# A change to a kernel

A Trainium2 kernel in Tile for eight cores. Each change is traced through the code before it is run; then its result is given, and at the end why.

## The inputs

From the reference program:

~~~python
kernel_name = 'mk_recurrent_d2_jaxref_r8_8caf19'
~~~

The reference program's inputs, by name, type and shape, before any split over the cores:

~~~text
L0_attn_x: bfloat16 [16, 256, 128]
L0_attn_W_w: bfloat16 [384, 128]
L0_attn_W_b: bfloat16 [384]
L0_attn_proj_w: bfloat16 [128, 128]
L0_attn_proj_b: bfloat16 [128]
L0_attn_ln_g: bfloat16 [128]
L0_attn_ln_b: bfloat16 [128]
L0_attn_rpb: bfloat16 [511, 16]
L0_ffn_gate_W: bfloat16 [128, 8]
L0_ffn_gate_b: bfloat16 [8]
L0_ffn_W1: bfloat16 [8, 128, 512]
L0_ffn_b1: bfloat16 [8, 512]
L0_ffn_W2: bfloat16 [8, 512, 128]
L0_ffn_b2: bfloat16 [8, 128]
L1_attn_W_Q: bfloat16 [128, 128]
L1_attn_W_K: bfloat16 [128, 128]
L1_attn_W_V: bfloat16 [128, 128]
L1_ffn_Wr: bfloat16 [128, 8]
L1_ffn_rb: bfloat16 [8]
L1_ffn_W1: bfloat16 [8, 128, 256]
L1_ffn_W2: bfloat16 [8, 256, 128]
L1_ffn_W3: bfloat16 [8, 128, 256]
L1_ffn_Ws1: bfloat16 [128, 256]
L1_ffn_Ws2: bfloat16 [256, 128]
L1_ffn_Ws3: bfloat16 [128, 256]
~~~

## The kernel

This version passes the check below. Parts that the changes do not touch are left out, as marked.

~~~python
import numpy as np
import ml_dtypes
from contextlib import ExitStack
import concourse.bass as bass
import concourse.tile as tile
from concourse import mybir
F32 = mybir.dt.float32
F16 = mybir.dt.float16
BF = mybir.dt.bfloat16
AF = mybir.ActivationFunctionType
ALU = mybir.AluOpType
AX = mybir.AxisListType
# ... lines 13 to 15 left out
def _constants():
    p = np.arange(128)
    ident = np.eye(128, dtype=np.float32)
    flip = np.eye(128, dtype=np.float32)[::-1].copy()
    upper = (p[:, None] <= p[None, :]).astype(np.float32)
    cb1 = np.concatenate([ident, flip, upper], axis=1).astype(ml_dtypes.bfloat16)
    n = PERM.astype(np.float64)
    decay = 0.9 ** np.abs(n[:, None] - n[None, :])
    decay = decay.reshape(2, 128, 256).transpose(1, 0, 2).reshape(128, 512).astype(ml_dtypes.bfloat16)
# ... lines 25 to 27 left out
    scale = scale_vec[None, :] ** power[:, None]
# ... lines 29 to 31 left out
    tabs = [np.cos(sinus) * scale, np.sin(sinus) * scale, np.cos(sinus) / scale, np.sin(sinus) / scale]
    tabs = np.concatenate([rep(a) for a in tabs], axis=1).astype(np.float16)
    iota = (np.arange(1024) + 1.0).astype(np.float16).reshape(1, 1024)
    masks = np.stack([((p % 32) // 8 == m) for m in range(4)], axis=1)
    prior = np.broadcast_to(np.arange(8, 0, -1), (128, 8))
    eoff = np.broadcast_to(128 * np.arange(8), (128, 8))
    scol = p[:, None] + 1 + 128 * np.arange(8)[None, :]
    cf = np.concatenate([masks, prior, eoff, scol], axis=1).astype(np.float32)
    blk = (np.arange(1024)[None, :] // 128 == np.arange(8)[:, None]).astype(ml_dtypes.bfloat16)
    return cb1, decay, tabs, iota, cf, blk
def kernel(tc, ins, outs):
    nc = tc.nc
    out = outs[0]
    ins = {k: v[tuple(slice(None) for _ in v.shape)] for k, v in ins.items()}
    consts = [nc.inline_tensor(a, name=n) for a, n in zip(_constants(), ("c_b", "c_decay", "c_tabs", "c_iota", "c_f", "c_blk"))]
    cb_d, decay_d, tabs_d, iota_d, cf_d, blk_d = consts
    with ExitStack() as st:
        st.enter_context(nc.allow_non_contiguous_dma(reason="small parameter loads"))
        st.enter_context(nc.allow_low_precision(reason="bf16 activations"))
        wp = st.enter_context(tc.tile_pool(name="weights", bufs=1))
        sp = st.enter_context(tc.tile_pool(name="work", bufs=2))
        dp = st.enter_context(tc.tile_pool(name="dram", bufs=1, space=bass.MemoryType.DRAM))
        pbig = st.enter_context(tc.tile_pool(name="pbig", bufs=2, space=bass.MemoryType.PSUM))
        pps = st.enter_context(tc.tile_pool(name="pps", bufs=4, space=bass.MemoryType.PSUM))
        def big():
            return pbig.tile([128, 1024], F32, name="big", tag="big")
        def ps(dt=F32):
            return pps.tile([128, 512 if dt == F32 else 1024], dt, name="ps", tag="ps")
        V, S, G, T = nc.vector, nc.scalar, nc.gpsimd, nc.tensor
        ld = nc.sync.dma_start
        sld = nc.scalar.dma_start
# ... lines 63 to 121 stand in the diff
            else:
                S.copy(out=dst, in_=src)
        def trans(dst, srcs, eng="v", perm=None):
            p = ps(BF)
            n = len(srcs)
            for i, s in enumerate(srcs):
                T.transpose(p[:, i * 128 : (i + 1) * 128], s, ident if perm is None else perm)
            evac(eng, dst, p[:, 0 : n * 128])
        def trans_nat(dst, srcs, eng, perm=None):
            p = ps(BF)
# ... lines 132 to 238 stand in the diff
                jj, mm = t // 2, t % 2
                for b2 in range(2):
                    for a in range(2):
                        r = slice(32 * (2 * jj + a), 32 * (2 * jj + a) + 32)
                        o = a * 512 + b2 * 256
                        T.matmul(s_ps[:, o : o + 256], lhsT=km[b][2 * mm + b2][r, 128:256], rhs=qT[b][r, :], start=True, stop=True)
                eb = EBv[:, jj, :, mm]
                pat = dict(a=2, b=2)
            else:
                jj = t - 4
                for m in range(4):
                    for a in range(2):
                        r = slice(32 * (2 * jj + a), 32 * (2 * jj + a) + 32)
                        o = a * 512 + m * 128
                        T.matmul(s_ps[:, o : o + 128], lhsT=km[b][m][r, 0:128], rhs=qT[b][r, 128:256], start=True, stop=True)
                eb = EB[:, 8 * jj : 8 * jj + 8, 0:128].rearrange("p (a b) q -> p a b q", a=2)
                pat = dict(a=2, b=4)
# ... lines 256 to 325 stand in the diff
        bps = ps()
        T.matmul(bps[0:1, 0:128], lhsT=wb3[:, 2:3], rhs=projT[:], start=True, stop=True)
# ... lines 328 to 335 stand in the diff
            y = ps()
            for i in range(2):
                sl = slice(i * 128, i * 128 + 128)
                T.matmul(y[:, sl], lhsT=oT[:].rearrange("d (p i) -> d i p", i=2)[:, i, :], rhs=projT[:], start=True, stop=False)
# ... lines 340 to 348 stand in the diff
            return sn
        def attention0(b):
            o_ps = pps.tile([128, 2, 16, 9], F32, name="o_ps", tag="ps")
            for h in range(16):
                j, m = h // 4, h % 4
                e0 = E0[b][(j // 2) * 2 + m // 2]
                o0 = (j % 2) * 512 + (m % 2) * 256
                e1 = E0[b][4 + j // 2]
                o1 = (j % 2) * 512 + m * 128
                T.matmul(o_ps[:, 0, h, :], lhsT=e0[:, o0 : o0 + 128], rhs=vs[b][:, 1, h, :], start=True, stop=True)
                T.matmul(o_ps[:, 1, h, :], lhsT=e0[:, o0 + 128 : o0 + 256], rhs=vs[b][:, 1, h, :], start=True, stop=False)
                T.matmul(o_ps[:, 1, h, :], lhsT=e1[:, o1 : o1 + 128], rhs=vs[b][:, 0, h, :], start=False, stop=True)
            rc = sp.tile([128, 2, 16], F32, name="rc", tag="rc")
            V.reciprocal(out=rc[:], in_=o_ps[:, :, :, 8])
            on = sp.tile([128, 2, 128], BF, name="on", tag="on")
            for i in range(2):
                V.tensor_mul(out=on[:, i, :].rearrange("p (h d) -> p h d", h=16), in0=o_ps[:, i, :, 0:8], in1=rc[:, i, :].rearrange("p (h o) -> p h o", o=1).broadcast_to([128, 16, 8]))
            cl = sp.tile([128, 2, 16], F32, name="cl", tag="cl")
            V.tensor_scalar(out=cl[:], in0=o_ps[:, :, :, 8], scalar1=1e-17, scalar2=1e35, op0=ALU.max, op1=ALU.min)
            V.tensor_tensor(out=fl[:, 32 * b : 32 * b + 32].rearrange("p (i h) -> p i h", i=2), in0=cl[:], in1=o_ps[:, :, :, 8], op=ALU.is_equal)
            return project0(xnT[b], on)
        def gate(fo_ap):
            th = sp.tile([128, 256], BF, name="th", tag="th")
            S.activation(out=th[:], in_=fo_ap, func=AF.Tanh, scale=0.5)
# ... lines 373 to 384 stand in the diff
                    T.matmul(slb[:, i * 128 : i * 128 + 128], lhsT=pob[:, k, i : i + 1].broadcast_to([128, 128]), rhs=ident, start=(k == 0), stop=(k == 1))
# ... lines 386 to 428 stand in the diff
        V.tensor_scalar(out=rg2[:], in0=rg[:], scalar1=-80.0, scalar2=30.0, op0=ALU.max, op1=ALU.min)
        V.tensor_tensor(out=rg2[:], in0=rg2[:], in1=rg[:], op=ALU.is_equal)
        V.tensor_mul(out=fl[0:16, 68:69], in0=rg2[:, 0:1], in1=rg2[:, 1:2])
        fps = ps()
        T.matmul(fps[0:1, 0:69], lhsT=ones[:, 0:1], rhs=fl[:], start=True, stop=True)
        fsum = wp.tile([1, 1], F32, name="fsum")
        V.reduce_sum(out=fsum[:], in_=fps[0:1, 0:69], axis=AX.X)
        flag = wp.tile([1, 1], mybir.dt.int32, name="flag")
        V.tensor_scalar(out=flag[:], in0=fsum[:], scalar1=8831.5, scalar2=None, op0=ALU.is_lt)
        fv = nc.values_load(flag[0:1, 0:1], min_val=0, max_val=1)
        def scaled(w_ap, tokens, dst, eng):
            dg = sp.tile([128, 8, 128], BF, name="dg", tag="dg")
            G.affine_select(
                out=dg[:], in_=w_ap.rearrange("p (e o) -> p e o", o=1).broadcast_to([128, 8, 128]),
                compare_op=ALU.is_equal, fill=0.0, base=0, pattern=[[0, 8], [-1, 128]], channel_multiplier=1,
            )
            for hf in range(2):
                p = ps()
                T.matmul(p[:], lhsT=tokens, rhs=dg[:, hf * 4 : hf * 4 + 4, :], start=True, stop=True)
                evac("v" if hf == eng else "s", dst[:, hf * 4 : hf * 4 + 4, :], p[:].rearrange("p (e t) -> p e t", e=4))
        def fallback():
# ... lines 450 to 452 left out
            for b in range(2):
                sl = slice(b * 256, b * 256 + 256)
# ... lines 455 to 459 left out
            with tc.For_i(0, 2) as bi:
# ... lines 461 to 517 left out
                for c in range(4):
                    hp = ps()
# ... lines 520 to 523 left out
                fo = ps()
                for i in range(2):
                    pr = un([128, 8, 128], BF, "pr")
                    for hf in range(2):
                        yp = ps()
# ... lines 529 to 538 left out
            for b in range(2):
                V.tensor_copy(out=x1[b][:].rearrange("p i d -> p (i d)"), in_=x1u[:, b * 256 : b * 256 + 256])
        with tc.If(fv > 0):
            fallback()
        wrot = wp.tile([128, 2, 128], BF, name="wrot")
        for i, w in enumerate((wq, wk)):
            src = w[:].rearrange("p (h two) -> p h two", two=2)
# ... lines 546 to 584 stand in the diff
                T.matmul(p[:, 0:256], lhsT=w[:], rhs=nT[:], start=True, stop=True)
                T.matmul(p[:, 256:512], lhsT=wrot[:, i, :], rhs=nT[:], start=True, stop=True)
                t = sp.tile([128, 512], BF, name="qkt", tag="qkt")
                V.tensor_mul(out=t[:], in0=p[:], in1=tab)
                r = sp.tile([128, 256], BF, name="qk", tag=f"qk{i}")
# ... lines 590 to 610 stand in the diff
            pT = sp.tile([128, 2, 256], BF, name="pT", tag="pT")
            trans(pT[:].rearrange("p a q -> p (a q)"), [pe[:, i, k * 128 : k * 128 + 128] for k in range(2) for i in range(2)], "v")
            op = ps()
            for i in range(2):
                for k2 in range(2):
                    T.matmul(op[:, i * 128 : i * 128 + 128], lhsT=pT[:, k2, i * 128 : i * 128 + 128], rhs=v[:, k2, :], start=(k2 == 0), stop=(k2 == 1))
            s1 = sp.tile([128, 2, 128], BF, name="s1", tag="s1t")
# ... lines 618 to 640 stand in the diff
                        T.matmul(ub[:, c * 256 : c * 256 + 256], lhsT=m1v[:, e, c, :], rhs=(xw[:, e, :] if e < 8 else nT[:]), start=True, stop=True)
                    hh = sp.tile([128, 2, 256], BF, name="hh", tag="hh", bufs=3)
                    o = (e - g0_) * 512
# ... lines 644 to 661 stand in the diff
            ov = out.rearrange("(r b) (p i) d -> b p r (i d)", b=2, i=2)
            for b in range(2):
# ... lines 664 to 666 left out
~~~

## The check

Each version is built for the chip and then run in the instruction-level simulator with its race detector on. The run must end, and the outputs must be finite and agree with the reference within bounds. A version can fail by a data race, a semaphore race, a deadlock, NaN or inf, wrong values, a read of memory that it has not written, or a refusal by the build. The simulator fills memory that was never written with NaN and refuses most reads of bytes that still belong to an earlier tile. Tile gives a tile its slot at its first write; tiles of one tag take their slots in the order in which the code first writes them, while other ready work may be reordered; a deadlock over slots is found when the kernel is built. The race detector takes semaphore waits and drains, with what follows from them, as order. Queue order serves between TensorE's matmuls and transposes, except in the row-tile case below; on another engine it does not order a compute instruction's write after an earlier compute instruction's read, whatever the distance. It also counts as data races, when nothing orders them, two engines on one PSUM bank and 32-partition quadrant, reads included; two matmuls from different row tiles of one tiling mode into one bank and quadrant; and two Pool instructions in which different Q7 cores both read or both write the same 16 partitions, the cores being counted from each operand's start partition. A wait on an engine's compute instruction covers its earlier compute instructions. Most reads of SBUF or PSUM bytes last written under another tensor's name are refused, padding included.

## Change 1, to the kernel above

~~~diff
--- before.py
+++ after.py
@@ -63,59 +63,79 @@
         gld = nc.gpsimd.dma_start
         x_d = ins["L0_attn_x"]
         xs = [wp.tile([128, 2, 128], BF, name=f"xs{b}") for b in range(2)]
-        ld(out=xs[0][:], in_=x_d[0].rearrange("(p i) d -> p i d", i=2))
-        ld(out=xs[1][:], in_=x_d[1].rearrange("(p i) d -> p i d", i=2))
         cb = wp.tile([128, 384], BF, name="cb")
-        sld(out=cb[:], in_=cb_d[:])
         ident, flip, upper = cb[:, 0:128], cb[:, 128:256], cb[:, 256:384]
         ww = wp.tile([128, 3, 128], BF, name="ww")
-        ld(out=ww[:], in_=ins["L0_attn_W_w"].rearrange("(s p) d -> p s d", p=128))
         rp = wp.tile([128, 2, 16], BF, name="rp")
-        sld(out=rp[:], in_=ins["L0_attn_rpb"][0:256, :].rearrange("(c p) h -> p c h", p=128))
         cf = wp.tile([128, 28], F32, name="cf")
-        sld(out=cf[:], in_=cf_d[:])
         hm, prior, eoff, scol = cf[:, 0:4], cf[:, 4:12], cf[:, 12:20], cf[:, 20:28]
         wb3 = wp.tile([128, 3], BF, name="wb3")
-        sld(out=wb3[:], in_=ins["L0_attn_W_b"].rearrange("(s p) -> p s", p=128))
         gw = wp.tile([128, 8], BF, name="gw")
-        sld(out=gw[:], in_=ins["L0_ffn_gate_W"])
-        def bcast_load(q, name, src, n):
-            t = wp.tile([128, n], BF, name=name)
-            q(out=t[:], in_=src.rearrange("(o d) -> o d", o=1).broadcast_to([128, n]))
-            return t
-        gb = bcast_load(sld, "gb", ins["L0_ffn_gate_b"], 8)
         iot = wp.tile([128, 1024], F16, name="iot")
-        ld(out=iot[:], in_=iota_d[:].broadcast_to([128, 1024]))
         pw = wp.tile([128, 128], BF, name="pw")
-        gld(out=pw[:], in_=ins["L0_attn_proj_w"])
         rowp = wp.tile([1, 128], BF, name="rowp")
-        gld(out=rowp[:], in_=ins["L0_attn_proj_b"].rearrange("(o d) -> o d", o=1))
         blk = wp.tile([128, 1024], BF, name="blk")
         b1 = wp.tile([128, 512], BF, name="b1")
         w1 = wp.tile([128, 8, 512], BF, name="w1")
         w2 = wp.tile([128, 8, 4, 128], BF, name="w2")
         b2 = wp.tile([128, 1024], BF, name="b2")
+        wq = wp.tile([128, 128], BF, name="wq")
+        wk = wp.tile([128, 128], BF, name="wk")
+        wv = wp.tile([128, 128], BF, name="wv")
+        wr = wp.tile([128, 8], BF, name="wr")
+        tabs = wp.tile([128, 1024], F16, name="tabs")
+        dec = wp.tile([128, 512], BF, name="dec")
+        m1 = wp.tile([128, 9, 256], BF, name="m1")
+        m3 = wp.tile([128, 9, 256], BF, name="m3")
+        m2 = wp.tile([128, 9, 2, 128], BF, name="m2")
+        EB = wp.tile([128, 16, 256], BF, name="EB")
+        erd = dp.tile([16, 384], BF, name="erd")
+        ER = wp.tile([16, 384], BF, name="ER")
+        qtab, ktab = tabs[:, 0:512], tabs[:, 512:1024]
+        decay = dec[:].rearrange("p (a k) -> p a k", a=2)
+        EBv = EB[:].rearrange("p (jj a mm b) q -> p jj a mm b q", jj=2, a=2, mm=2)
+        def bcast_load(q, name, src, n):
+            t = wp.tile([128, n], BF, name=name)
+            q(out=t[:], in_=src.rearrange("(o d) -> o d", o=1).broadcast_to([128, n]))
+            return t
+        MS = tc.manual_schedule
+        ET = mybir.EngineType
+        with MS(engines={ET.SP}):
+            ld(out=xs[0][:], in_=x_d[0].rearrange("(p i) d -> p i d", i=2))
+            ld(out=gw[:], in_=ins["L0_ffn_gate_W"])
+            ld(out=ww[:], in_=ins["L0_attn_W_w"].rearrange("(s p) d -> p s d", p=128))
+            ld(out=cf[:], in_=cf_d[:])
+            gb = bcast_load(ld, "gb", ins["L0_ffn_gate_b"], 8)
+        sld(out=xs[1][:], in_=x_d[1].rearrange("(p i) d -> p i d", i=2))
+        sld(out=cb[:], in_=cb_d[:])
+        sld(out=rp[:], in_=ins["L0_attn_rpb"][0:256, :].rearrange("(c p) h -> p c h", p=128))
+        sld(out=wb3[:], in_=ins["L0_attn_W_b"].rearrange("(s p) -> p s", p=128))
+        with MS(engines={ET.SP}):
+            ld(out=iot[:], in_=iota_d[:].broadcast_to([128, 1024]))
+            for e in range(0, 8, 4):
+                ld(out=w1[:, e : e + 4, :], in_=ins["L0_ffn_W1"][e : e + 4].rearrange("e d h -> d e h"))
         ones = wp.tile([128, 128], BF, name="ones")
         V.memset(ones[:], 1.0)
-        nhalf = wp.tile([128, 2], F32, name="nhalf")
+        fl = wp.tile([128, 69], BF, name="fl")
+        nhalf = wp.tile([128, 4], F32, name="nhalf")
         G.memset(nhalf[:], -0.5)
-        fl = wp.tile([128, 69], BF, name="fl")
-        G.memset(fl[:, 68:69], 1.0)
-        def stats(src, tag):
-            st6 = sp.tile([128, 2, 6], F32, name="st6", tag=tag + "6")
-            mv = sp.tile([128, 2, 2], F32, name="mv", tag=tag + "mv")
-            for i in range(2):
-                V.bn_stats(out=st6[:, i, :], in_=src[:, i, :])
-            for i in range(2):
+        def stats(srcs, tag):
+            n = len(srcs)
+            st6 = sp.tile([128, n, 6], F32, name="st6", tag=tag + "6")
+            mv = sp.tile([128, n, 2], F32, name="mv", tag=tag + "mv")
+            rs = sp.tile([128, n], F32, name="rs", tag=tag + "rs")
+            for i in range(n):
+                V.bn_stats(out=st6[:, i, :], in_=srcs[i])
+            for i in range(n):
                 V.bn_aggr(out=mv[:, i, :], in_=st6[:, i, :])
-            ve = sp.tile([128, 2], F32, name="ve", tag=tag + "ve")
+            ve = sp.tile([128, n], F32, name="ve", tag=tag + "ve")
             V.tensor_scalar_add(out=ve[:], in0=mv[:, :, 1], scalar1=1e-5)
-            rs = sp.tile([128, 2], F32, name="rs", tag=tag + "rs")
-            G.tensor_tensor(out=rs[:], in0=ve[:], in1=nhalf[:], op=ALU.pow)
+            G.tensor_tensor(out=rs[:], in0=ve[:], in1=nhalf[:, 0:n], op=ALU.pow)
             return mv, rs
-        def normalise(dst, src, mv, rs):
-            for i in range(2):
-                V.tensor_scalar(out=dst[:, i, :], in0=src[:, i, :], scalar1=mv[:, i, 0:1], scalar2=rs[:, i : i + 1], op0=ALU.subtract, op1=ALU.mult)
+        def normalise(dsts, srcs, mv, rs):
+            for i, (dst, src) in enumerate(zip(dsts, srcs)):
+                V.tensor_scalar(out=dst, in0=src, scalar1=mv[:, i, 0:1], scalar2=rs[:, i : i + 1], op0=ALU.subtract, op1=ALU.mult)
+        two = lambda t: [t[:, i, :] for i in range(2)]
         def evac(eng, dst, src):
             if eng == "v":
                 V.tensor_copy(out=dst, in_=src)
@@ -132,107 +152,157 @@
             for i, s in enumerate(srcs):
                 T.transpose(p[:, i * 128 : (i + 1) * 128], s, ident if perm is None else perm)
             evac(eng, dst.rearrange("d (p i) -> d i p", i=2), p[:, 0:256].rearrange("d (i p) -> d i p", i=2))
-        mv0, rs0, xn = [], [], []
+        bc3 = lambda t, n: t.rearrange("p (o e) -> p o e", o=1).broadcast_to([128, n, 8])
+        bl3 = lambda t, n: t.rearrange("p (i o) -> p i o", o=1).broadcast_to([128, n, 8])
+        def first_max(lv, n, dst, tag):
+            mx = sp.tile([128, n], F32, name="mx", tag=tag + "mx")
+            V.reduce_max(out=mx[:], in_=lv, axis=AX.X)
+            eq = sp.tile([128, n, 8], F32, name="eq", tag=tag + "eq")
+            V.tensor_tensor(out=eq[:], in0=lv, in1=bl3(mx[:], n), op=ALU.is_equal)
+            V.tensor_mul(out=eq[:], in0=eq[:], in1=bc3(prior, n))
+            pm = sp.tile([128, n], F32, name="pm", tag=tag + "pm")
+            V.reduce_max(out=pm[:], in_=eq[:], axis=AX.X)
+            V.tensor_tensor(out=dst, in0=eq[:], in1=bl3(pm[:], n), op=ALU.is_equal)
+        start_order = MS(engines={ET.DVE, ET.Activation, ET.Pool, ET.PE})
+        start_order.__enter__()
+        G.memset(ER[:, 0:128], 0.0)
+        G.memset(fl[:, 68:69], 1.0)
+        vs = [wp.tile([128, 2, 16, 9], BF, name=f"vs{b}") for b in range(2)]
+        xT = [wp.tile([128, 256], BF, name=f"xT{b}") for b in range(2)]
+        xn = [wp.tile([128, 2, 128], BF, name=f"xn{b}") for b in range(2)]
+        xnT = [wp.tile([128, 256], BF, name=f"xnT{b}") for b in range(2)]
+        xnR = [wp.tile([128, 256], BF, name=f"xnR{b}") for b in range(2)]
+        qT = [wp.tile([128, 256], BF, name=f"qT{b}") for b in range(2)]
+        km = [[wp.tile([128, 256], BF, name=f"km{m}_{b}") for m in range(4)] for b in range(2)]
+        mv0, rs0 = [], []
         for b in range(2):
-            mv, rs = stats(xs[b], "s0")
-            t = wp.tile([128, 2, 128], BF, name=f"xn{b}")
-            normalise(t, xs[b], mv, rs)
+            mv, rs = stats(two(xs[b]), "s0")
             mv0.append(mv)
             rs0.append(rs)
-            xn.append(t)
+            trans(xT[b][:], two(xs[b]), "s")
+        for b in range(2):
+            G.memset(vs[b][:, :, :, 8:9], 1.0)
+        for c in range(4):
+            gld(out=b1[32 * c : 32 * c + 8, :], in_=ins["L0_ffn_b1"])
+            gld(out=blk[32 * c : 32 * c + 8, :], in_=blk_d[:])
+        gps = ps()
+        T.matmul(gps[:, 0:8], lhsT=ones[:], rhs=gw[:], start=True, stop=True)
+        gc = wp.tile([128, 8], F32, name="gc")
+        V.scalar_tensor_tensor(out=gc[:], in0=gps[:, 0:8], scalar=-1.0 / 128, in1=gw[:], op0=ALU.mult, op1=ALU.add)
+        gh = wp.tile([128, 2, 8], BF, name="gh")
+        V.tensor_copy(out=gh[:, 0, :], in_=gc[:])
+        V.tensor_sub(out=gh[:, 1, :], in0=gc[:], in1=gh[:, 0, :])
+        lps = ps()
+        for i in range(4):
+            for k in range(2):
+                T.matmul(lps[:, i * 8 : i * 8 + 8], lhsT=xT[i // 2][:, (i % 2) * 128 : (i % 2) * 128 + 128], rhs=gh[:, k, :], start=(k == 0), stop=(k == 1))
         wT = wp.tile([128, 384], BF, name="wT")
         trans(wT[:], [ww[:, i, :] for i in range(3)], "s")
-        ER = wp.tile([16, 384], BF, name="ER")
-        G.memset(ER[:, 0:128], 0.0)
+        for b in range(2):
+            normalise(two(xn[b]), two(xs[b]), mv0[b], rs0[b])
+        lg = wp.tile([128, 4, 8], F32, name="lg")
+        for i in range(4):
+            V.scalar_tensor_tensor(out=lg[:, i, :], in0=lps[:, i * 8 : i * 8 + 8], scalar=rs0[i // 2][:, i % 2 : i % 2 + 1], in1=gb[:], op0=ALU.mult, op1=ALU.add)
+        mk = wp.tile([128, 4, 8], BF, name="mk")
+        first_max(lg[:], 4, mk[:], "t0")
         rps = ps()
         T.matmul(rps[0:16, 128:256], lhsT=rp[:, 0, :], rhs=flip, start=True, stop=True)
         T.matmul(rps[0:16, 0:128], lhsT=rp[:, 1, :], rhs=flip, start=True, stop=True)
+        for b in range(2):
+            trans_nat(xnT[b][:], two(xn[b]), "s")
+            trans_nat(xnR[b][:], two(xn[b])[::-1], "s", flip)
+        pe2 = wp.tile([128, 2, 4, 8], F32, name="pe2")
+        V.tensor_mul(out=pe2[:, 1], in0=mk[:], in1=bc3(eoff, 4))
+        cps = ps()
+        for i in range(4):
+            for i2 in range(i + 1):
+                T.matmul(cps[:, i * 8 : i * 8 + 8], lhsT=(upper if i2 == i else ones[:]), rhs=mk[:, i2, :], start=(i2 == 0), stop=(i2 == i))
+        V.tensor_mul(out=pe2[:, 0], in0=cps[:, 0:32].rearrange("p (i e) -> p i e", i=4), in1=mk[:])
+        po = wp.tile([128, 2, 4], F32, name="po")
+        V.reduce_sum(out=po[:], in_=pe2[:], axis=AX.X)
+        slot = wp.tile([128, 4], F32, name="slot")
+        V.tensor_add(out=slot[:], in0=po[:, 0, :], in1=po[:, 1, :])
+        Pd = []
+        for i in range(4):
+            t = wp.tile([128, 1024], BF, name=f"Pd{i}")
+            V.tensor_scalar(out=t[:], in0=iot[:], scalar1=slot[:, i : i + 1], scalar2=None, op0=ALU.is_equal)
+            Pd.append(t)
         rmx = wp.tile([16, 2], F32, name="rmx")
         V.reduce_max(out=rmx[:, 0:1], in_=rps[0:16, 0:256], axis=AX.X)
         ch = wp.tile([16, 1], F32, name="ch")
         V.tensor_scalar(out=ch[:], in0=rmx[:, 0:1], scalar1=rps[0:16, 0:1], scalar2=-0.5, op0=ALU.add, op1=ALU.mult)
         S.activation(out=ER[:, 128:384], in_=rps[0:16, 0:256], func=AF.Exp, bias=ch[:], scale=1.0)
         V.tensor_reduce(out=rmx[:, 1:2], in_=rps[0:16, 0:256], axis=AX.X, op=ALU.min)
-        erd = dp.tile([16, 384], BF, name="erd")
-        ld(out=erd[:], in_=ER[:])
-        EB = wp.tile([128, 16, 256], BF, name="EB")
-        base = erd[:, 1:257]
-        for hh in range(2):
-            src = bass.AP(tensor=base.tensor, offset=base.offset + hh * 8 * 384, ap=[[1, 128], [384, 8], [1, 256]])
-            ld(out=EB[:, hh * 8 : hh * 8 + 8, :], in_=src)
-        EBv = EB[:].rearrange("p (jj a mm b) q -> p jj a mm b q", jj=2, a=2, mm=2)
-        for c in range(4):
-            gld(out=b1[32 * c : 32 * c + 8, :], in_=ins["L0_ffn_b1"])
-            gld(out=blk[32 * c : 32 * c + 8, :], in_=blk_d[:])
-        for e in range(0, 8, 4):
-            ld(out=w1[:, e : e + 4, :], in_=ins["L0_ffn_W1"][e : e + 4].rearrange("e d h -> d e h"))
-        for e in range(0, 8, 4):
-            ld(out=w2[:, e : e + 4], in_=ins["L0_ffn_W2"][e : e + 4].rearrange("e (p c) d -> p e c d", c=4))
-        ld(out=b2[:], in_=ins["L0_ffn_b2"].rearrange("e d -> (e d)").rearrange("(o f) -> o f", o=1).broadcast_to([128, 1024]))
-        lng = bcast_load(ld, "lng", ins["L0_attn_ln_g"], 128)
-        lnb = bcast_load(ld, "lnb", ins["L0_attn_ln_b"], 128)
-        wq = wp.tile([128, 128], BF, name="wq")
-        wk = wp.tile([128, 128], BF, name="wk")
-        wv = wp.tile([128, 128], BF, name="wv")
-        ld(out=wq[:], in_=ins["L1_attn_W_Q"])
-        ld(out=wk[:], in_=ins["L1_attn_W_K"])
-        ld(out=wv[:], in_=ins["L1_attn_W_V"])
-        wr = wp.tile([128, 8], BF, name="wr")
-        ld(out=wr[:], in_=ins["L1_ffn_Wr"])
-        rb = bcast_load(ld, "rb", ins["L1_ffn_rb"], 8)
-        tabs = wp.tile([128, 1024], F16, name="tabs")
-        ld(out=tabs[:], in_=tabs_d[:])
-        qtab, ktab = tabs[:, 0:512], tabs[:, 512:1024]
-        dec = wp.tile([128, 512], BF, name="dec")
-        ld(out=dec[:], in_=decay_d[:])
-        decay = dec[:].rearrange("p (a k) -> p a k", a=2)
-        m1 = wp.tile([128, 9, 256], BF, name="m1")
-        m3 = wp.tile([128, 9, 256], BF, name="m3")
-        m2 = wp.tile([128, 9, 2, 128], BF, name="m2")
-        ld(out=m3[:, 0:8, :], in_=ins["L1_ffn_W3"].rearrange("e d h -> d e h"))
-        ld(out=m1[:, 0:8, :], in_=ins["L1_ffn_W1"].rearrange("e d h -> d e h"))
-        ld(out=m2[:, 0:8], in_=ins["L1_ffn_W2"].rearrange("e (p c) d -> p e c d", c=2))
-        ld(out=m3[:, 8, :], in_=ins["L1_ffn_Ws3"])
-        ld(out=m1[:, 8, :], in_=ins["L1_ffn_Ws1"])
-        ld(out=m2[:, 8], in_=ins["L1_ffn_Ws2"].rearrange("(p c) d -> p c d", c=2))
+        with MS(engines={ET.SP}):
+            ld(out=erd[:], in_=ER[:])
+            base = erd[:, 1:257]
+            for hh in range(2):
+                src = bass.AP(tensor=base.tensor, offset=base.offset + hh * 8 * 384, ap=[[1, 128], [384, 8], [1, 256]])
+                ld(out=EB[:, hh * 8 : hh * 8 + 8, :], in_=src)
+            for e in range(0, 8, 4):
+                ld(out=w2[:, e : e + 4], in_=ins["L0_ffn_W2"][e : e + 4].rearrange("e (p c) d -> p e c d", c=4))
+            ld(out=b2[:], in_=ins["L0_ffn_b2"].rearrange("e d -> (e d)").rearrange("(o f) -> o f", o=1).broadcast_to([128, 1024]))
+            ld(out=pw[:], in_=ins["L0_attn_proj_w"])
+            ld(out=rowp[:], in_=ins["L0_attn_proj_b"].rearrange("(o d) -> o d", o=1))
+            lng = bcast_load(ld, "lng", ins["L0_attn_ln_g"], 128)
+            lnb = bcast_load(ld, "lnb", ins["L0_attn_ln_b"], 128)
+            ld(out=wq[:], in_=ins["L1_attn_W_Q"])
+            ld(out=wk[:], in_=ins["L1_attn_W_K"])
+            ld(out=wv[:], in_=ins["L1_attn_W_V"])
+            ld(out=wr[:], in_=ins["L1_ffn_Wr"])
+            rb = bcast_load(ld, "rb", ins["L1_ffn_rb"], 8)
+            ld(out=tabs[:], in_=tabs_d[:])
+            ld(out=dec[:], in_=decay_d[:])
+            ld(out=m3[:, 0:8, :], in_=ins["L1_ffn_W3"].rearrange("e d h -> d e h"))
+            ld(out=m1[:, 0:8, :], in_=ins["L1_ffn_W1"].rearrange("e d h -> d e h"))
+            ld(out=m2[:, 0:8], in_=ins["L1_ffn_W2"].rearrange("e (p c) d -> p e c d", c=2))
+            ld(out=m3[:, 8, :], in_=ins["L1_ffn_Ws3"])
+            ld(out=m1[:, 8, :], in_=ins["L1_ffn_Ws1"])
+            ld(out=m2[:, 8], in_=ins["L1_ffn_Ws2"].rearrange("(p c) d -> p c d", c=2))
         wbf = wp.tile([128, 3], F32, name="wbf")
         V.tensor_copy(out=wbf[:], in_=wb3[:])
         kbm = wp.tile([128, 4], F32, name="kbm")
         V.tensor_scalar_mul(out=kbm[:], in0=hm, scalar1=wbf[:, 1:2])
-        def masked_keys(kps, tag, b):
-            res = []
+        isq = float(1.0 / np.sqrt(128.0))
+        xps = [ps() for _ in range(2)]
+        for i in range(4):
+            for hf in range(2):
+                T.matmul(xps[hf][:], lhsT=xn[i // 2][:, i % 2, :], rhs=Pd[i][:, hf * 512 : hf * 512 + 512], start=(i == 0), stop=(i == 3))
+        xe = [wp.tile([128, 512], BF, name=f"xe{hf}") for hf in range(2)]
+        for hf in range(2):
+            evac("vs"[hf], xe[hf][:], xps[hf][:])
+        start_order.__exit__(None, None, None)
+        pob = wp.tile([128, 2, 4], BF, name="pob")
+        V.tensor_copy(out=pob[:], in_=po[:])
+        V.tensor_scalar(out=fl[:, 64:68], in0=po[:, 0, :], scalar1=128.5, scalar2=None, op0=ALU.is_lt)
+        w1v = w1[:].rearrange("p e (q c) -> p e c q", c=4)
+        h0 = wp.tile([128, 4, 1024], BF, name="h0")
+        def experts_in(hf):
+            hs = slice(hf * 512, hf * 512 + 512)
+            hp = [big() for _ in range(2)]
+            for c in range(4):
+                r = slice(32 * c, 32 * c + 8)
+                T.matmul(hp[c // 2][:, (c % 2) * 512 : (c % 2) * 512 + 512], lhsT=b1[r, :].rearrange("e (q c) -> e c q", c=4)[:, c, :], rhs=blk[r, hs], start=True, stop=True, skip_group_check=True)
+            for c in range(4):
+                for e4 in range(4):
+                    e = hf * 4 + e4
+                    o = (c % 2) * 512 + e4 * 128
+                    T.matmul(hp[c // 2][:, o : o + 128], lhsT=w1v[:, e, c, :], rhs=xe[hf][:, e4 * 128 : e4 * 128 + 128], start=False, stop=True, skip_group_check=True)
+                if c % 2 == 1:
+                    S.activation(out=h0[:, c - 1 : c + 1, hs], in_=hp[c // 2][:].rearrange("p (c s) -> p c s", c=2), func=AF.Gelu)
+        for hf in range(2):
+            experts_in(hf)
+        def attention_inputs(b):
+            p = ps()
+            T.matmul(p[:, 0:256], lhsT=wT[:, 0:128], rhs=xnT[b][:], start=True, stop=True)
+            T.matmul(p[:, 256:512], lhsT=wT[:, 128:256], rhs=xnR[b][:], start=True, stop=True)
+            V.tensor_scalar_add(out=qT[b][:], in0=p[:, 0:256], scalar1=wbf[:, 0:1])
             for m in range(4):
-                t = wp.tile([128, 256], BF, name=f"{tag}{m}_{b}")
-                if m % 2 == 0:
-                    S.activation(out=t[:], in_=kps, func=AF.Identity, bias=kbm[:, m : m + 1], scale=hm[:, m : m + 1])
-                else:
-                    V.tensor_scalar(out=t[:], in0=kps, scalar1=wbf[:, 1:2], scalar2=hm[:, m : m + 1], op0=ALU.add, op1=ALU.mult)
-                res.append(t)
-            return res
-        xnT, xnR, qT, km, vs = [], [], [], [], []
-        isq = float(1.0 / np.sqrt(128.0))
-        for b in range(2):
-            t = wp.tile([128, 256], BF, name=f"xnT{b}")
-            trans_nat(t[:], [xn[b][:, i, :] for i in range(2)], "v")
-            r = wp.tile([128, 256], BF, name=f"xnR{b}")
-            trans_nat(r[:], [xn[b][:, 1 - i, :] for i in range(2)], "s", flip)
-            xnT.append(t)
-            xnR.append(r)
+                V.tensor_scalar(out=km[b][m][:], in0=p[:, 256:512], scalar1=wbf[:, 1:2], scalar2=hm[:, m : m + 1], op0=ALU.add, op1=ALU.mult)
             p = ps()
-            T.matmul(p[:, 0:256], lhsT=wT[:, 0:128], rhs=t[:], start=True, stop=True)
-            T.matmul(p[:, 256:512], lhsT=wT[:, 128:256], rhs=r[:], start=True, stop=True)
-            q = wp.tile([128, 256], BF, name=f"qT{b}")
-            V.tensor_scalar_add(out=q[:], in0=p[:, 0:256], scalar1=wbf[:, 0:1])
-            qT.append(q)
-            km.append(masked_keys(p[:, 256:512], "km", b))
-        def values(b):
-            v = wp.tile([128, 2, 16, 9], BF, name=f"vs{b}")
-            G.memset(v[:, :, :, 8:9], 1.0)
-            p = ps()
             for i in range(2):
                 T.matmul(p[:, i * 128 : (i + 1) * 128], lhsT=xnR[b][:, i * 128 : (i + 1) * 128], rhs=wT[:, 256:384], start=True, stop=True)
-            V.tensor_copy(out=v[:, :, :, 0:8], in_=p[:, 0:256].rearrange("p (i h d) -> p i h d", i=2, h=16))
-            return v
+            V.tensor_copy(out=vs[b][:, :, :, 0:8], in_=p[:, 0:256].rearrange("p (i h d) -> p i h d", i=2, h=16))
         def scores0(b, t):
             s_ps = big()
             if t < 4:
@@ -256,70 +326,14 @@
             e = sp.tile([128, 1024], BF, name="e", tag="e", bufs=12)
             S.activation(out=e[:], in_=s_ps[:], func=AF.Exp, scale=isq)
             ev = e[:].rearrange("p (a b q) -> p a b q", **pat)
-            eng = G if t in POOL_T else V
+            eng = G if t in POOL_T[b] else V
             eng.tensor_mul(out=ev, in0=ev, in1=eb)
             return e
-        POOL_T = (1, 3)
-        gps = ps()
-        T.matmul(gps[:, 0:8], lhsT=ones[:], rhs=gw[:], start=True, stop=True)
-        gc = wp.tile([128, 8], F32, name="gc")
-        V.scalar_tensor_tensor(out=gc[:], in0=gps[:, 0:8], scalar=-1.0 / 128, in1=gw[:], op0=ALU.mult, op1=ALU.add)
-        gh = wp.tile([128, 2, 8], BF, name="gh")
-        V.tensor_copy(out=gh[:, 0, :], in_=gc[:])
-        V.tensor_sub(out=gh[:, 1, :], in0=gc[:], in1=gh[:, 0, :])
+        POOL_T = ((1, 3), (0, 2))
+        attention_inputs(0)
         E0 = [[], []]
         E0[0] = [scores0(0, t) for t in range(6)]
-        bc3 = lambda t, n: t.rearrange("p (o e) -> p o e", o=1).broadcast_to([128, n, 8])
-        bl3 = lambda t, n: t.rearrange("p (i o) -> p i o", o=1).broadcast_to([128, n, 8])
-        def first_max(lv, n, dst, tag):
-            mx = sp.tile([128, n], F32, name="mx", tag=tag + "mx")
-            V.reduce_max(out=mx[:], in_=lv, axis=AX.X)
-            eq = sp.tile([128, n, 8], F32, name="eq", tag=tag + "eq")
-            V.tensor_tensor(out=eq[:], in0=lv, in1=bl3(mx[:], n), op=ALU.is_equal)
-            V.tensor_mul(out=eq[:], in0=eq[:], in1=bc3(prior, n))
-            pm = sp.tile([128, n], F32, name="pm", tag=tag + "pm")
-            V.reduce_max(out=pm[:], in_=eq[:], axis=AX.X)
-            V.tensor_tensor(out=dst, in0=eq[:], in1=bl3(pm[:], n), op=ALU.is_equal)
-        lg = wp.tile([128, 4, 8], F32, name="lg")
-        for b in range(2):
-            xT = wp.tile([128, 256], BF, name=f"xT{b}")
-            trans(xT[:], [xs[b][:, i, :] for i in range(2)], "v")
-            lps = ps()
-            for i in range(2):
-                for k in range(2):
-                    T.matmul(lps[:, i * 8 : i * 8 + 8], lhsT=xT[:, i * 128 : (i + 1) * 128], rhs=gh[:, k, :], start=(k == 0), stop=(k == 1))
-            V.tensor_mul(out=lg[:, 2 * b : 2 * b + 2, :], in0=lps[:, 0:16].rearrange("p (i e) -> p i e", i=2), in1=bl3(rs0[b][:], 2))
-        V.tensor_add(out=lg[:], in0=lg[:], in1=bc3(gb[:], 4))
-        mk = wp.tile([128, 4, 8], BF, name="mk")
-        first_max(lg[:], 4, mk[:], "t0")
-        cps = ps()
-        for i in range(4):
-            for i2 in range(i + 1):
-                T.matmul(cps[:, i * 8 : i * 8 + 8], lhsT=(upper if i2 == i else ones[:]), rhs=mk[:, i2, :], start=(i2 == 0), stop=(i2 == i))
-        pe2 = wp.tile([128, 2, 4, 8], F32, name="pe2")
-        V.tensor_mul(out=pe2[:, 0], in0=cps[:, 0:32].rearrange("p (i e) -> p i e", i=4), in1=mk[:])
-        V.tensor_mul(out=pe2[:, 1], in0=mk[:], in1=bc3(eoff, 4))
-        po = wp.tile([128, 2, 4], F32, name="po")
-        V.reduce_sum(out=po[:], in_=pe2[:], axis=AX.X)
-        slot = wp.tile([128, 4], F32, name="slot")
-        V.tensor_add(out=slot[:], in0=po[:, 0, :], in1=po[:, 1, :])
-        pob = wp.tile([128, 2, 4], BF, name="pob")
-        V.tensor_copy(out=pob[:], in_=po[:])
-        V.tensor_scalar(out=fl[:, 64:68], in0=po[:, 0, :], scalar1=128.5, scalar2=None, op0=ALU.is_lt)
-        Pd = []
-        for i in range(4):
-            t = wp.tile([128, 1024], BF, name=f"Pd{i}")
-            V.tensor_scalar(out=t[:], in0=iot[:], scalar1=slot[:, i : i + 1], scalar2=None, op0=ALU.is_equal)
-            Pd.append(t)
-        xe = wp.tile([128, 1024], BF, name="xe")
-        for hf in range(2):
-            p = ps()
-            for i in range(4):
-                T.matmul(p[:], lhsT=xn[i // 2][:, i % 2, :], rhs=Pd[i][:, hf * 512 : hf * 512 + 512], start=(i == 0), stop=(i == 3))
-            evac("v", xe[:, hf * 512 : hf * 512 + 512], p[:])
-        E0[1] = [scores0(1, t) for t in range(6)]
-        for b in range(2):
-            vs.append(values(b))
+        attention_inputs(1)
         projT = wp.tile([128, 128], BF, name="projT")
         trans(projT[:], [pw[:]], "v")
         brow = wp.tile([1, 128], BF, name="brow")
@@ -328,8 +342,8 @@
         V.tensor_add(out=brow[:], in0=bps[0:1, 0:128], in1=rowp[:])
         lng2 = wp.tile([128, 128], BF, name="lng2")
         lnb2 = wp.tile([128, 128], BF, name="lnb2")
-        G.tensor_scalar_mul(out=lng2[:], in0=lng[:], scalar1=0.5)
-        G.tensor_scalar_mul(out=lnb2[:], in0=lnb[:], scalar1=0.5)
+        V.tensor_scalar_mul(out=lng2[:], in0=lng[:], scalar1=0.5)
+        V.tensor_scalar_mul(out=lnb2[:], in0=lnb[:], scalar1=0.5)
         def project0(xT_, on):
             oT = sp.tile([128, 256], BF, name="oT", tag="oT")
             trans(oT[:], [on[:, i, :] for i in range(2)], "v")
@@ -340,9 +354,9 @@
                 T.matmul(y[:, sl], lhsT=xT_[:].rearrange("d (p i) -> d i p", i=2)[:, i, :], rhs=ident, start=False, stop=False)
                 T.matmul(y[:, sl], lhsT=ones[0:1, :], rhs=brow[:], start=False, stop=True)
             yv = y[:, 0:256].rearrange("p (i d) -> p i d", i=2)
-            mv, rs = stats(yv, "sy")
+            mv, rs = stats(two(yv), "sy")
             sn = sp.tile([128, 2, 128], BF, name="sn", tag="sn")
-            normalise(sn, yv, mv, rs)
+            normalise(two(sn), two(yv), mv, rs)
             bc = lambda t: t[:].rearrange("p (o d) -> p o d", o=1).broadcast_to([128, 2, 128])
             V.tensor_mul(out=sn[:], in0=sn[:], in1=bc(lng2))
             V.tensor_add(out=sn[:], in0=sn[:], in1=bc(lnb2))
@@ -373,12 +387,11 @@
             g2 = sp.tile([128, 2, 128], BF, name="g2", tag="g2")
             V.scalar_tensor_tensor(out=g2[:].rearrange("p i d -> p (i d)"), in0=th[:], scalar=1.0, in1=fo_ap, op0=ALU.add, op1=ALU.mult)
             return g2
-        w1v = w1[:].rearrange("p e (q c) -> p e c q", c=4)
         x1 = [wp.tile([128, 2, 128], F32, name=f"x1_{b}") for b in range(2)]
         def combine0(b, sn, g2):
             V.tensor_mul(out=sn[:], in0=sn[:], in1=g2[:])
             V.tensor_add(out=x1[b][:], in0=sn[:], in1=xs[b][:])
-        def ffn0():
+        def experts_out():
             slb = ps()
             for i in range(4):
                 for k in range(2):
@@ -386,43 +399,28 @@
             sl16 = wp.tile([128, 512], F16, name="sl16")
             evac("v", sl16[:], slb[:])
             PT = wp.tile([128, 8, 512], BF, name="PT")
-            for e in range(8):
-                V.tensor_scalar(out=PT[:, e, :], in0=sl16[:], scalar1=scol[:, e : e + 1], scalar2=None, op0=ALU.is_equal)
-            h = wp.tile([128, 4, 1024], BF, name="h0")
-            ye = wp.tile([128, 1024], BF, name="ye")
+            ye = [wp.tile([128, 512], BF, name=f"ye{hf}") for hf in range(2)]
             for hf in range(2):
-                hs = slice(hf * 512, hf * 512 + 512)
-                hp = [big() for _ in range(2)]
-                for c in range(4):
-                    r = slice(32 * c, 32 * c + 8)
-                    T.matmul(hp[c // 2][:, (c % 2) * 512 : (c % 2) * 512 + 512], lhsT=b1[r, :].rearrange("e (q c) -> e c q", c=4)[:, c, :], rhs=blk[r, hs], start=True, stop=True, skip_group_check=True)
-                for c in range(4):
-                    for e4 in range(4):
-                        e = hf * 4 + e4
-                        o = (c % 2) * 512 + e4 * 128
-                        T.matmul(hp[c // 2][:, o : o + 128], lhsT=w1v[:, e, c, :], rhs=xe[:, e * 128 : e * 128 + 128], start=False, stop=True, skip_group_check=True)
-                    if c % 2 == 1:
-                        S.activation(out=h[:, c - 1 : c + 1, hs], in_=hp[c // 2][:].rearrange("p (c s) -> p c s", c=2), func=AF.Gelu)
-            for hf in range(2):
-                hs = slice(hf * 512, hf * 512 + 512)
+                for e in range(4 * hf, 4 * hf + 4):
+                    V.tensor_scalar(out=PT[:, e, :], in0=sl16[:], scalar1=scol[:, e : e + 1], scalar2=None, op0=ALU.is_equal)
                 yp = ps()
                 for e4 in range(4):
                     e = hf * 4 + e4
                     for c in range(4):
-                        T.matmul(yp[:, e4 * 128 : e4 * 128 + 128], lhsT=h[:, c, e * 128 : e * 128 + 128], rhs=w2[:, e, c, :], start=(c == 0), stop=(c == 3))
-                V.tensor_add(out=ye[:, hs], in0=yp[:], in1=b2[:, hs])
+                        T.matmul(yp[:, e4 * 128 : e4 * 128 + 128], lhsT=h0[:, c, e * 128 : e * 128 + 128], rhs=w2[:, e, c, :], start=(c == 0), stop=(c == 3))
+                V.tensor_add(out=ye[hf][:], in0=yp[:], in1=b2[:, hf * 512 : hf * 512 + 512])
             res = []
             fo = ps()
             for i in range(4):
                 for e in range(8):
-                    T.matmul(fo[:, i * 128 : i * 128 + 128], lhsT=PT[:, e, i * 128 : i * 128 + 128], rhs=ye[:, e * 128 : e * 128 + 128], start=(e == 0), stop=(e == 7))
+                    T.matmul(fo[:, i * 128 : i * 128 + 128], lhsT=PT[:, e, i * 128 : i * 128 + 128], rhs=ye[e // 4][:, (e % 4) * 128 : (e % 4) * 128 + 128], start=(e == 0), stop=(e == 7))
                 if i % 2 == 1:
                     res.append(gate(fo[:, (i - 1) * 128 : (i + 1) * 128]))
             return res
-        sn = [attention0(b) for b in range(2)]
-        g0 = ffn0()
+        g0 = experts_out()
+        E0[1] = [scores0(1, t) for t in range(6)]
         for b in range(2):
-            combine0(b, sn[b], g0[b])
+            combine0(b, attention0(b), g0[b])
         rg = wp.tile([16, 2], F32, name="rg")
         V.tensor_scalar_add(out=rg[:], in0=rmx[:], scalar1=ch[:])
         rg2 = wp.tile([16, 2], F32, name="rg2")
@@ -546,39 +544,9 @@
             dst = wrot[:, i, :].rearrange("p (h two) -> p h two", two=2)
             G.tensor_scalar_mul(out=dst[:, :, 0], in0=src[:, :, 1], scalar1=-1.0)
             G.tensor_copy(out=dst[:, :, 1], in_=src[:, :, 0])
-        def pre1(b):
-            mv, rs = stats(x1[b], "s1")
-            n1 = sp.tile([128, 2, 128], BF, name="n1", tag="n1")
-            normalise(n1, x1[b], mv, rs)
-            nT = sp.tile([128, 256], BF, name="nT", tag="nT")
-            trans(nT[:], [n1[:, i, :] for i in range(2)], "v")
-            lp = ps()
-            for i in range(2):
-                T.matmul(lp[:, i * 8 : i * 8 + 8], lhsT=nT[:, i * 128 : i * 128 + 128], rhs=wr[:], start=True, stop=True)
-            l = sp.tile([128, 2, 8], F32, name="l", tag="l")
-            V.tensor_scalar_mul(out=l[:], in0=lp[:, 0:16].rearrange("p (i e) -> p i e", i=2), scalar1=isq)
-            lr = sp.tile([128, 2, 8], F32, name="lr", tag="lr")
-            V.tensor_add(out=lr[:], in0=l[:], in1=bc3(rb[:], 2))
-            ma = sp.tile([128, 2, 8], F32, name="ma", tag="ma")
-            first_max(lr[:], 2, ma[:], "t1")
-            V.scalar_tensor_tensor(out=lr[:], in0=ma[:], scalar=-1e30, in1=lr[:], op0=ALU.mult, op1=ALU.add)
-            mb = sp.tile([128, 2, 8], F32, name="mb", tag="mb")
-            first_max(lr[:], 2, mb[:], "t2")
-            df = sp.tile([128, 2, 8], F32, name="df", tag="df")
-            V.tensor_sub(out=df[:], in0=ma[:], in1=mb[:])
-            dm = sp.tile([128, 2, 8], F32, name="dm", tag="dm")
-            V.tensor_mul(out=dm[:], in0=df[:], in1=l[:])
-            dl = sp.tile([128, 2], F32, name="dl", tag="dl")
-            V.reduce_sum(out=dl[:], in_=dm[:], axis=AX.X)
-            th = sp.tile([128, 2], F32, name="wth", tag="wth")
-            S.activation(out=th[:], in_=dl[:], func=AF.Tanh, scale=0.5)
-            V.tensor_add(out=ma[:], in0=ma[:], in1=mb[:])
-            V.tensor_mul(out=df[:], in0=df[:], in1=bl3(th[:], 2))
-            V.tensor_add(out=df[:], in0=df[:], in1=ma[:])
-            wg = sp.tile([128, 2, 8], BF, name="wg", tag="wg")
-            V.tensor_scalar_mul(out=wg[:], in0=df[:], scalar1=0.5)
-            return n1, nT, wg
-        def attention1(b, nT):
+        m1v = m1[:].rearrange("p e (q c) -> p e c q", c=2)
+        m3v = m3[:].rearrange("p e (q c) -> p e c q", c=2)
+        def qkv1(nT):
             qk = []
             for i, (w, tab) in enumerate(((wq, qtab), (wk, ktab))):
                 p = ps()
@@ -590,21 +558,24 @@
                 V.tensor_add(out=r[:], in0=t[:, 0:256], in1=t[:, 256:512])
                 qk.append(r)
             q, k = qk
+            s_ps = ps()
+            for i in range(2):
+                T.matmul(s_ps[:, i * 256 : i * 256 + 256], lhsT=q[:, i * 128 : i * 128 + 128], rhs=k[:], start=True, stop=True)
+            mx = sp.tile([128, 2], F32, name="mx1", tag="mx1")
+            V.reduce_max(out=mx[:], in_=s_ps[:].rearrange("p (i k) -> p i k", i=2), axis=AX.X, negate=True)
+            pe = sp.tile([128, 2, 256], BF, name="pe", tag="pe")
+            sm = sp.tile([128, 2], F32, name="sm", tag="sm")
+            for i in range(2):
+                S.activation(out=pe[:, i, :], in_=s_ps[:, i * 256 : i * 256 + 256], func=AF.Exp, bias=mx[:, i : i + 1], scale=1.0, accum_out=sm[:, i : i + 1])
+            return pe, sm
+        def values1(nT):
             vp = ps()
             for i in range(2):
                 T.matmul(vp[:, i * 128 : i * 128 + 128], lhsT=nT[:, i * 128 : i * 128 + 128], rhs=wv[:], start=True, stop=True)
             v = sp.tile([128, 2, 128], BF, name="v", tag="v")
             S.copy(out=v[:].rearrange("p i d -> p (i d)"), in_=vp[:, 0:256])
-            s_ps = ps()
-            for i in range(2):
-                T.matmul(s_ps[:, i * 256 : i * 256 + 256], lhsT=q[:, i * 128 : i * 128 + 128], rhs=k[:], start=True, stop=True)
-            mx = sp.tile([128, 2], F32, name="mx1", tag="mx1")
-            V.reduce_max(out=mx[:], in_=s_ps[:].rearrange("p (i k) -> p i k", i=2), axis=AX.X)
-            V.tensor_scalar_mul(out=mx[:], in0=mx[:], scalar1=-1.0)
-            pe = sp.tile([128, 2, 256], BF, name="pe", tag="pe")
-            sm = sp.tile([128, 2], F32, name="sm", tag="sm")
-            for i in range(2):
-                S.activation(out=pe[:, i, :], in_=s_ps[:, i * 256 : i * 256 + 256], func=AF.Exp, bias=mx[:, i : i + 1], scale=1.0, accum_out=sm[:, i : i + 1])
+            return v
+        def mix1(pe, sm, v):
             rc = sp.tile([128, 2], F32, name="rc1", tag="rc1")
             V.reciprocal(out=rc[:], in_=sm[:])
             V.tensor_mul(out=pe[:], in0=pe[:], in1=decay)
@@ -618,23 +589,19 @@
             for i in range(2):
                 V.tensor_scalar_mul(out=s1[:, i, :], in0=op[:, i * 128 : i * 128 + 128], scalar1=rc[:, i : i + 1])
             return s1
-        m1v = m1[:].rearrange("p e (q c) -> p e c q", c=2)
-        m3v = m3[:].rearrange("p e (q c) -> p e c q", c=2)
-        def weighted(n1, wg):
-            xw = sp.tile([128, 8, 256], BF, name="xw", tag="xw")
-            for i in range(2):
-                scaled(wg[:, i, :], n1[:, i, :], xw[:, :, i * 128 : i * 128 + 128], i)
-            return xw
+        def gate_part(nT, g0_, ng):
+            vb = big()
+            for e in range(g0_, g0_ + ng):
+                for c in range(2):
+                    o = (e - g0_) * 512 + c * 256
+                    T.matmul(vb[:, o : o + 256], lhsT=m3v[:, e, c, :], rhs=nT[:], start=True, stop=True)
+            sl = sp.tile([128, 1024], BF, name="sl", tag="sl", bufs=3)
+            S.activation(out=sl[:, 0 : ng * 512], in_=vb[:, 0 : ng * 512], func=AF.Silu)
+            return sl
         def ffn1(b, nT, xw):
             acc = ps()
-            for g0_, ng in ((0, 2), (2, 2), (4, 2), (6, 2), (8, 1)):
-                vb = big()
-                for e in range(g0_, g0_ + ng):
-                    for c in range(2):
-                        o = (e - g0_) * 512 + c * 256
-                        T.matmul(vb[:, o : o + 256], lhsT=m3v[:, e, c, :], rhs=nT[:], start=True, stop=True)
-                sl = sp.tile([128, 1024], BF, name="sl", tag="sl")
-                S.activation(out=sl[:, 0 : ng * 512], in_=vb[:, 0 : ng * 512], func=AF.Silu)
+            for g0_, ng in ((8, 1), (0, 2), (2, 2), (4, 2), (6, 2)):
+                sl = gate_part(nT, g0_, ng)
                 for e in range(g0_, g0_ + ng):
                     ub = ps()
                     for c in range(2):
@@ -644,18 +611,52 @@
                     V.tensor_mul(out=hh[:].rearrange("p c t -> p (c t)"), in0=ub[:], in1=sl[:, o : o + 512])
                     for i in range(2):
                         for c in range(2):
-                            T.matmul(acc[:, i * 128 : i * 128 + 128], lhsT=hh[:, c, i * 128 : i * 128 + 128], rhs=m2[:, e, c, :], start=(e == 0 and c == 0 and i == 0), stop=(e == 8 and c == 1), skip_group_check=True)
+                            T.matmul(acc[:, i * 128 : i * 128 + 128], lhsT=hh[:, c, i * 128 : i * 128 + 128], rhs=m2[:, e, c, :], start=(e == 8 and c == 0 and i == 0), stop=(e == 7 and c == 1), skip_group_check=True)
             gg = sp.tile([128, 2, 128], BF, name="gg", tag="gg")
             S.activation(out=gg[:].rearrange("p i d -> p (i d)"), in_=acc[:, 0:256], func=AF.Silu)
             return gg
         mine = [wp.tile([128, 256], BF, name=f"mine{b}") for b in range(2)]
         every = [wp.tile([128, 8, 256], BF, name=f"every{b}") for b in range(2)]
         with tc.collective(replica_groups=[list(range(8))], shared_outs=[every[0][:], every[1][:]], sems=2) as cc:
-            pre = [pre1(b) for b in range(2)]
-            s1 = [attention1(b, pre[b][1]) for b in range(2)]
-            xw = [weighted(pre[b][0], pre[b][2]) for b in range(2)]
+            x1t = two(x1[0]) + two(x1[1])
+            mv, rs = stats(x1t, "s1")
+            n1 = [wp.tile([128, 2, 128], BF, name=f"n1_{b}") for b in range(2)]
+            normalise(two(n1[0]) + two(n1[1]), x1t, mv, rs)
+            nT = [wp.tile([128, 256], BF, name=f"nT{b}") for b in range(2)]
             for b in range(2):
-                gg = ffn1(b, pre[b][1], xw[b])
+                trans(nT[b][:], two(n1[b]), "s")
+            pes = [qkv1(nT[b]) for b in range(2)]
+            lp = ps()
+            for i in range(4):
+                T.matmul(lp[:, i * 8 : i * 8 + 8], lhsT=nT[i // 2][:, (i % 2) * 128 : (i % 2) * 128 + 128], rhs=wr[:], start=True, stop=True)
+            wide = lambda name, dt=F32: wp.tile([128, 4, 8], dt, name=name)
+            l, lr, ma, mb, df, dm, wg = wide("l"), wide("lr"), wide("ma"), wide("mb"), wide("df"), wide("dm"), wide("wg", BF)
+            V.tensor_scalar_mul(out=l[:], in0=lp[:, 0:32].rearrange("p (i e) -> p i e", i=4), scalar1=isq)
+            V.tensor_add(out=lr[:], in0=l[:], in1=bc3(rb[:], 4))
+            first_max(lr[:], 4, ma[:], "t1")
+            V.scalar_tensor_tensor(out=lr[:], in0=ma[:], scalar=-1e30, in1=lr[:], op0=ALU.mult, op1=ALU.add)
+            first_max(lr[:], 4, mb[:], "t2")
+            V.tensor_sub(out=df[:], in0=ma[:], in1=mb[:])
+            V.tensor_mul(out=dm[:], in0=df[:], in1=l[:])
+            dl = wp.tile([128, 4], F32, name="dl")
+            V.reduce_sum(out=dl[:], in_=dm[:], axis=AX.X)
+            th1 = wp.tile([128, 4], F32, name="th1")
+            S.activation(out=th1[:], in_=dl[:], func=AF.Tanh, scale=0.5)
+            V.tensor_add(out=ma[:], in0=ma[:], in1=mb[:])
+            V.tensor_mul(out=df[:], in0=df[:], in1=bl3(th1[:], 4))
+            V.tensor_add(out=df[:], in0=df[:], in1=ma[:])
+            V.tensor_scalar_mul(out=wg[:], in0=df[:], scalar1=0.5)
+            xw = []
+            for b in range(2):
+                t = wp.tile([128, 8, 256], BF, name=f"xw{b}")
+                for i in range(2):
+                    scaled(wg[:, 2 * b + i, :], n1[b][:, i, :], t[:, :, i * 128 : i * 128 + 128], i)
+                xw.append(t)
+            s1 = []
+            for b in range(2):
+                s1.append(mix1(*pes[b], values1(nT[b])))
+            for b in range(2):
+                gg = ffn1(b, nT[b], xw[b])
                 V.tensor_mul(out=s1[b][:], in0=s1[b][:], in1=gg[:])
                 V.tensor_add(out=mine[b][:].rearrange("p (i d) -> p i d", i=2), in0=s1[b][:], in1=x1[b][:])
                 cc.remote_dma_broadcast_einops(every[b][:], mine[b][:], remote_sem=cc.sems[b], repeat="R p f -> S p R f")
~~~

### Trace

1. Hunks in the diff's order.
 - Loads: tiles are declared first. Loads move between the SP, ACT and Pool queues under `MS(engines={ET.SP})`. `nhalf` grows to [128, 4]. `stats`/`normalise` take lists.
 - Start region: `start_order` fixes the order on DVE, ACT, Pool and PE. It holds the statistics, router, `Pd`, `xps`, `ER` and `xe`. Tag "ps" (4 one-bank slots) is touched.
 - `experts_in` moves up and uses tag "big" (2 slots of 2 banks). `attention_inputs` replaces `masked_keys` and `values`.
 - `POOL_T` becomes per batch, and the old router block goes.
 - `lng2`/`lnb2` move from Pool to DVE, and `project0` uses the list helpers.
 - `ffn0` becomes `experts_out`, with `ye` split in two. `E0[1]` comes later.
 - Layer 1: `attention1` is split into `qkv1`, `values1` and `mix1`, and the body of `pre1` moves into the collective block. Router tiles become [128, 4, 8] in `wp`. `ffn1` starts with group (8, 1).

2. Load order on SP. Could `ld(out=erd[:], in_=ER[:])` close a cycle by standing before `w2`, `b2` and `pw`? `ER` needs `G.memset(ER[:, 0:128], 0.0)` and the `Exp` of `rps`. `rps` needs `rp` and `flip` (ACT queue). The ACT work in front of that `Exp` needs `xs`, `ww`, `gw` and `cb`; the DVE work before `ch` also needs `cf`, `gb` and `iot`. All SP loads among these precede `erd`, and nothing before the `Exp` needs `w2`, `b2`, `pw` or later loads. No cycle.

3. The EB read. `base.offset + hh * 8 * 384` with steps [1,128], [384,8], [1,256] starts at column 1, so the last column is 1+127+255 = 383. `ER` has 384 columns: 0..127 from the memset, 128..383 from the `Exp`. Every byte is written before the store, and the loads follow it in code on the same tensor, so Tile tracks that dependency.

4. PSUM slots of "ps" in the fixed region, in first-write order: xT0, xT1, gps, lps, wT, rps, xnT0, xnR0, xnT1, xnR1, cps, xps0, xps1. Does a fixed engine order block a release?
 - wT and rps take the slots of xT0 and xT1, released by ACT copies that come first on ACT.
 - xnT0 takes the gps slot, freed by `gc`, which is early on DVE.
 - xnR0 takes the lps slot, freed by the four `lg` instructions, or the wT slot if the ACT copy frees that first. DVE reaches them after `normalise`, which needs only `rs0` from Pool.
 - xnT1 and xnR1 likely take the other of those two and xnT0's, since rps is still held.
 - cps takes xnR0's; xps0 and xps1 take xnT1's and xnR1's, or cps's. Their releases are ACT copies ahead of the `Exp`, or the DVE multiply ahead of `Pd`.
 - rps is freed by the min reduction after `Pd`; nothing ahead of it on DVE needs the fourth slot.
 Every wait points to something earlier.

5. Cross-engine order there. DVE: statistics, `gc`, `gh`, `normalise`, `lg`, `first_max`, `pe2[:, 1]`, `pe2[:, 0]`, `Pd`, `reduce_max`. PE: `lps` needs `gh`, and `gh` needs `gps`, issued earlier on PE. `cps` needs `mk`, which DVE writes before it waits for `cps`. Pool: memsets, pow 0, pow 1, `vs` memsets, loads; each pow needs its own `ve`. ACT: xT0, xT1, wT, four transposes' copies, `Exp`, `xe1`. The graph has no loop.

6. Values of the router. `lg` is `lps * rs0 + gb` in one instruction with scalar `rs0[i // 2][:, i % 2 : i % 2 + 1]`. For i=0: xT0 columns 0..127; i=2: xT1 columns 0..127; i=3: xT1 columns 128..255. The old code multiplied by `rs0[b]` and added `gb`, the same formula. Tags `s0mv` and `s0rs` have two slots and two live tiles. Each lps group closes (k=0 start, k=1) before the next opens in the bank, so cleared bits hurt nothing already finished. DVE takes one PSUM tensor here, as the PSUM page of the Trainium skill requires.

7. `xps`: two groups interleave, hf 0 and 1, but `xps[hf]` are two tiles and so two banks. The i=0 `start` of one does not clear the other's bits. `xe[hf]` is then read at `e4 * 128`, columns 0..511 of the right half.

8. `experts_in`. For c=0..3 the bias matmul uses rows 32c..32c+7 and lands in `hp[c // 2]`, columns (c%2)*512. That is 2 KiB each, so four row tiles reach four banks. Each has `start=True` over all 512 columns, and the W1 matmuls accumulate with all 128 rows afterwards. Does hf=1 meet a bank from another row tile? Slot reuse waits for the Gelu that read the bank, which itself waits for the matmuls. In `scores0` the two row tiles a=0,1 go to columns 0 and 512, separate banks, and reuse waits for the `Exp`.

9. `attention_inputs`. `km[b][m]` is `(p + wbf) * hm`; the former ACT form was hm*p + hm*b, equal for a 0/1 mask. Scalars `wbf` and `hm` are both F32. `vs` column 8 comes from Pool, columns 0..7 from DVE, and both precede `attention0`. All Pool operands start at partition 0, so no different Q7 cores share partitions. `kbm` is only left without a printed reader.

10. `experts_out` and its order. `ye[e // 4][:, (e % 4) * 128 ...]`: e=0 gives ye0 0..127, e=5 gives ye1 128..255, e=7 gives ye1 384..511. `PT` 0..3 then 4..7 are all written before `fo`. Tag `e` has 12 slots for 12 tiles. `g2` has two slots for two live gates, and `sn` is made and used one batch at a time. "ps" there needs at most slb, yp, yp, fo, then o_ps, the oT transpose and y in turn, each freed by operations on earlier data.

11. Helper signatures. `two(yv)` and `two(sn)` supply 2-D slices, and `nhalf[:, 0:n]` covers n=2 and n=4 within 4 columns. Could the fallback still call the old forms? Its lines are left out, so nothing is judged from them.

12. Layer 1 router and attention. `lp` covers i=0..3 in 32 columns. `dl` is l_a − l_b, `dm` reads `df` before `df` is overwritten, and `wg` is half of (ma+mb)+(ma−mb)·tanh. `scaled(wg[:, 2 * b + i, :], ...)` for b=1, i=1 takes row 3. `reduce_max(..., negate=True)` gives the bias that the removed multiply by −1 gave. `pe` and `sm` have two slots, filled for b=0,1 and held until `mix1`: two live, no third request. The new `wp` names (l, lr, ma, mb, df, dm, wg, dl, th1, n1_b, nTb, xwb) repeat no printed `wp` name, so no slot is shared.

13. `ffn1`. The order is e = 8, 0, 1, ..., 7. `start` is true only at e=8, c=0, i=0. By the PSUM page of the Trainium skill this clears the bits over the whole bank, so the first i=1 matmul (e=8, c=0) overwrites and later ones add. `stop` at e=7 is the last pass. Had the old `e == 0` stayed, e=8's sum would be lost; the line was moved with the order. For e=8, o = 0 and `sl[:, 0:512]` is exactly what the Silu wrote; rhs is `nT`. In "ps", acc holds one slot and ub rotates over the other three. `sl` has three slots.

14. Space: `xw` moves from two rotating slots to two fixed tiles of the same size, `n1`/`nT` likewise, `xe`/`ye` are split at equal total, and `sl` gains 2 KiB. Growth is small, and the total cannot be formed.

15. Weighing. No fault was met. The riskiest new access is the fixed order around slot reuse in "ps", closed by the four `lg` lines, which free `lps` ahead of `first_max` on DVE. Next is the accumulator start, closed by `start=(e == 8 and c == 0 and i == 0)`. What remains open lies in left-out fallback lines and builder behaviour. The forecast is a pass.

Verdict before the run: it passes the check (chance of passing: 82 in 100).

### Result

The version passed the check.

## Why change 1 passed

A near version was refused by the build:

~~~text
AssertionError: tensor_scalar on nc.gpsimd: op0=add and op1=pow must each be one of bypass, add, subtract, mult, max, min, is_equal, is_gt, is_ge, is_le, is_lt, the Pool engine's TENSOR_SCALAR op set (neuron-cc: NCC_IXCG966 "Instruction engine check failed (Pool)"; a bit-vector op pair is a Vector-engine-only form there, NCC_IBIR766). not_equal and the bit-vector ops run on nc.vector.tensor_scalar; divide, pow, mod and abs_max on neither engine's tensor_scalar
~~~

From that version to this one:

~~~diff
--- before.py
+++ after.py
@@ -118,4 +118,6 @@
         V.memset(ones[:], 1.0)
         fl = wp.tile([128, 69], BF, name="fl")
+        nhalf = wp.tile([128, 4], F32, name="nhalf")
+        G.memset(nhalf[:], -0.5)
         def stats(srcs, tag):
             n = len(srcs)
@@ -127,5 +129,7 @@
             for i in range(n):
                 V.bn_aggr(out=mv[:, i, :], in_=st6[:, i, :])
-            G.tensor_scalar(out=rs[:], in0=mv[:, :, 1], scalar1=1e-5, scalar2=-0.5, op0=ALU.add, op1=ALU.pow)
+            ve = sp.tile([128, n], F32, name="ve", tag=tag + "ve")
+            V.tensor_scalar_add(out=ve[:], in0=mv[:, :, 1], scalar1=1e-5)
+            G.tensor_tensor(out=rs[:], in0=ve[:], in1=nhalf[:, 0:n], op=ALU.pow)
             return mv, rs
         def normalise(dsts, srcs, mv, rs):
~~~

The place closest to a break is the reciprocal root in `stats`, which every printed call of `normalise` uses.

The near version ran it as one Pool instruction, `G.tensor_scalar(..., op0=ALU.add, op1=ALU.pow)`. The build refused this, naming `op0=add and op1=pow`. The rule comes from that message: on Pool, tensor_scalar's ops must be in a listed set, which has add but not pow. The message also says pow is on neither engine's tensor_scalar, so moving that fused line to the Vector engine would not have served.

The passing version splits the work. `V.tensor_scalar_add(out=ve[:], in0=mv[:, :, 1], scalar1=1e-5)` adds the epsilon. `G.tensor_tensor(out=rs[:], in0=ve[:], in1=nhalf[:, 0:n], op=ALU.pow)` takes the exponent from a tensor, a form that the kernel before the change already used and that the passing build accepted.

Read as `nhalf[:, 0:n]`, the exponent tile must then exist at full width. `nhalf` is [128, 4], filled by `G.memset(nhalf[:], -0.5)`, and the layer 1 call passes four slices, so `nhalf[:, 0:n]` reads four written columns. The [128, 2] tile of the kernel before the change would have been too narrow for that call (not run).

On a chip. No chip run of this version is shown, and a pass in the simulator leaves that open.

The trace in hindsight. The forecast was right.

Step 11 came nearest to the deciding place: it counted `nhalf[:, 0:n]` against four columns. Step 5 placed the two pows in Pool's order. Neither asked whether Pool accepts `pow` in `tensor_tensor`, though the kernel before the change, which passes, already used that form; the near version was refused over `pow` in `tensor_scalar`.

The pass settles the doubts about slot order in steps 4 and 5 and the accumulator start in step 13 for this build and simulator. Step 11 left the fallback's calls open because those lines are left out. Step 14 formed no space total; the build found room.

To carry over. When a change rewrites a helper that does arithmetic on the Pool engine, check each op against the set that the exact instruction form accepts there, and check that any constant tile standing in for a scalar, where it is sliced to the call's width and not broadcast, is as wide as the largest call.
